# Multi-layer graph neural network forward pass with edge sums and graph attention

A Trainium2 kernel in raw Bass, and a series of changes to it. Each change is traced through the code, then its result is given.

The kernel prepares edge records by destination and by source, then runs the seven edge passes in `PASSES`. In a pass GpSimd gathers table rows from DRAM into a ring, the vector engine builds one-hot matrices, the tensor engine multiplies the two into PSUM banks 0 to 4, and the vector engine adds each product into a tile of `acc`. For `l0` and `l1` the next layer's work per tile is woven into the pass as slots, which use PSUM banks `BANK_T` and `BANK_P`; after the turns, `more_slots` either loops over `BY_TURNS` further slots or calls `skip` to add their semaphore counts, and then runs `TAIL` slots. The attention pass works in halves of five steps through `gat_halves`, with four ring slots and stages that run one to three halves ahead. Explicit semaphores carry every order between engines, and several of them receive a first count from a start-up memset.

## The inputs

The reference program's inputs, by name, type and shape:

~~~text
x: float32 [6250, 256]
src: int32 [100000]
dst: int32 [100000]
edge_type_2: int32 [100000]
L0_gnn_W_in: float32 [256, 256]
L0_gnn_b_in: float32 [256]
L0_gnn_W_agg: float32 [3, 256, 256]
L0_gnn_W_self: float32 [3, 256, 256]
L0_gnn_b_hid: float32 [3, 256]
L0_gnn_W_out: float32 [256, 256]
L0_gnn_b_out: float32 [256]
L1_gnn_W: float32 [256, 256]
L1_gnn_att_src: float32 [8, 32]
L1_gnn_att_dst: float32 [8, 32]
L1_gnn_bias: float32 [256]
L1_gnn_gamma: float32 [256]
L1_gnn_beta: float32 [256]
L2_gnn_W0: float32 [256, 256]
L2_gnn_b0: float32 [256]
L2_gnn_g0: float32 [256]
L2_gnn_beta0: float32 [256]
L2_gnn_W1: float32 [256, 256]
L2_gnn_b1: float32 [256]
L2_gnn_g1: float32 [256]
L2_gnn_beta1: float32 [256]
L3_gnn_W_rel: float32 [2, 256, 256]
L3_gnn_b_rel: float32 [2, 256]
L3_gnn_W_ih: float32 [1024, 256]
L3_gnn_b_ih: float32 [1024]
L3_gnn_b_hh: float32 [1024]
L3_gnn_W1: float32 [128, 256]
L3_gnn_b1: float32 [128]
L3_gnn_W2: float32 [128, 128]
L3_gnn_b2: float32 [128]
L3_gnn_W3: float32 [256, 128]
L3_gnn_b3: float32 [256]
~~~

## The kernel

This version passes the check below. Parts that the changes do not touch are left out, as marked.

~~~python
from contextlib import ExitStack
import concourse.bass as bass
from concourse import mybir
F32 = mybir.dt.float32
I32 = mybir.dt.int32
I16 = mybir.dt.int16
BF16 = mybir.dt.bfloat16
ALU = mybir.AluOpType
ACT = mybir.ActivationFunctionType
AX = mybir.AxisListType.X
P = 128
LN_EPS = 1e-5
SLOPE = 0.2
def build(nc, io, out):
    N, D = io["x"].shape
    E = io["src"].shape[0]
    HEADS, DH = io["L1_gnn_att_src"].shape
    T = -(-N // P)
    NP = T * P
    C = -(-E // P)
    EP = C * P
    STEPS = C + T - 1
    U = 10
    HALF = U // 2
    TURNS = STEPS // U
    assert TURNS * U == STEPS
    SB = -(-(STEPS + HALF) // P)
    B = 7
    K = T // B
    assert K * B == T
    GW = D + HEADS
    NODE = 14
    assert 2 * NP <= 1 << NODE
    LAST = N - (T - 1) * P
    H2 = D // 2
    Q = D // P
    ctx = ExitStack()
    with ctx:
        def sb(name, shape, dt=F32):
            return ctx.enter_context(nc.sbuf_tensor(name, shape, dt))
        sems = {}
        def sem(name):
            if name not in sems:
                sems[name] = ctx.enter_context(nc.semaphore(name))
            return sems[name]
        def dram(name, shape, dt=F32):
            return nc.dram_tensor(name, shape, dt).ap()
        BY_DST, BY_SRC = 0, 1
        recs = [dram("recs_by_dst", (C, P), I32), dram("recs_by_src", (C, P), I32)]
        tile_row_dram = dram("tile_row_dram", (2, SB, P), I16)
        SPARE = T
# ... lines 52 to 55 left out
        def tiled(ap):
            return ap.rearrange("(t p) c -> p t c", p=P)
# ... lines 58 to 63 left out
        HB = 8
# ... lines 65 to 126 left out
        SLOTS = 17
        SORT_TURNS = C // (2 * SLOTS)
# ... lines 129 to 146 left out
        psum = ctx.enter_context(nc.psum_tensor("psum", [P, 8, 512], F32))
        psT = psum[:, 0:4, :].rearrange("p b (f c) -> p (b f) c", c=P)
        BANKS = 4
        GB = HALF
        ps_oh = psum[:, 5:7, :].rearrange("p b (f c) -> p (b f) c", c=P)
        ps_log = psum[:, 7, 0:HALF * 2 * HEADS].rearrange("p (u h) -> p u h", u=HALF)
        LOADS = {
# ... lines 154 to 170 left out
        W, R, NLOADS = {}, {}, {}
# ... lines 172 to 190 left out
        def row(ph, name, n=D):
            return pbuf[:, R[ph, name]:R[ph, name] + n]
        def over_batch(ap):
            return ap.unsqueeze(1).broadcast_to([P, B, ap.shape[1]])
        def heads(ap):
            return ap.rearrange("p (h d) -> p h d", h=HEADS)
        block = ctx.enter_context(nc.Block())
        PASSES = ["in", "l0", "l1", "l2", "ga", "s0", "s1"]
        SLOT_PHASES = ["l0", "l1"]
        STORES = [0 if ph in SLOT_PHASES else K for ph in PASSES[:-1]] + [2 * K]
        STORED = {ph: 1 + sum(STORES[:g]) for g, ph in enumerate(PASSES)}
        ALL_STORED = {ph: STORED[ph] + n for ph, n in zip(PASSES, STORES)}
        ACC_READ = {ph: (ph + "_pre", T) for ph in PASSES if ph not in SLOT_PHASES} | {"ga": ("ga_x2", T)}
        ZEROED = [g for g, ph in enumerate(PASSES) if ph not in SLOT_PHASES]
        TABLE_OF = [tables[n] for n in (0, 1, 0, 0, 0, 1, 0)]
        TRANSPOSED = {"in": ["in_u", "in_tab"], "l2": ["l2_u", "l2_tab"],
                      "ga": ["ga_tab"], "s0": ["s0_tab"], "s1": ["s1_u0", "s1_v0", "s1_v1"],
                      "fi": ["fi_i", "fi_1", "fi_2", "fi_3"]}
        PRODUCTS = TRANSPOSED | {"s1": ["s1_u0", "s1_u1", "s1_v0", "s1_v1"], "fi": ["fi_i", "fi_g", "fi_o", "fi_1", "fi_2", "fi_3"]}
        TABLES = {ph: [ph + "_tab"] for ph in PASSES if ph != "s1" and ph not in SLOT_PHASES}
        NORMS = {"in": ["in"], "l2": ["l2"], "ga": ["ga"], "s0": ["s0"], "s1": ["s1", "s1b"]}
        LN_BIASED = {"in": ["in"], "l2": ["l2"], "ga": ["ga"], "s1": ["s1b"]}
        PRODUCT_UNITS = [u for names in PRODUCTS.values() for u in names]
        FREE = BANKS - 1
        def count(units, k, unit, items=1, j=None):
            before = 0
            for names in units.values():
# ... lines 218 to 221 left out
        ORDER = [BY_DST if ph in ("l2", "s1") else BY_SRC for ph in PASSES]
        GAT = PASSES.index("l2")
        HALVES, FIRST, FINAL = STEPS // HALF, 2, 4
        GAT_TURNS = (HALVES - FIRST - FINAL) // 4
        assert FIRST + 4 * GAT_TURNS + FINAL == HALVES
        ONEHOTS = [g * (STEPS + HALF) - (HALF if g > GAT else 0) for g in range(len(PASSES))]
        def filled(g, h):
            n = -(-(HALVES - h) // 4)
            return (TURNS * (g - (g > GAT)) if h < 2 else 0) + (n if g > GAT else 0)
        def slot_sem(r, u):
            return sem(f"gathered{r * HALF + u}") if r < 2 else sem(f"gathered_half{r}")
        def gat_halves(eng, half, tiles=None):
            def run(n0, count, at):
                got = tiles(n0, count) if tiles else None
                for m in range(count):
                    n = n0 + m
                    half(n, (at + m) % 4, *([got[m]] if tiles else []))
            run(0, FIRST, 0)
            with eng.Fori(0, GAT_TURNS) as i:
                run(i * 4 + FIRST, 4, FIRST)
            run(HALVES - FINAL, FINAL, HALVES - FINAL)
        TAIL = 3
        BY_TURNS = T - TAIL
        NS = TURNS + BY_TURNS + TAIL
        SLOT_T = {"l0": ["tab"], "l1": ["tab"]}
        SLOT_P = {"l0": ["tab"], "l1": ["tab"]}
        BANK_T, BANK_P = 5, 6
        def slot_count(units, ph, n, unit=None):
            names = units[ph] if units else [None]
            before = sum(len(units[p]) if units else 1 for p in SLOT_PHASES[:SLOT_PHASES.index(ph)]) * NS
            return n * len(names) + (before + names.index(unit) + 1)
        def more_slots(eng, reg, o, slot, skip, regs=None):
            eng.load([reg], left_row[0:1, o, 2 * T - 1:2 * T])
            with eng.If(eng.snap(reg) < BY_TURNS):
                with eng.Fori(0, BY_TURNS) as m:
                    if regs:
                        eng.load(regs, left_row[0:1, o, bass.ds(m * 2, 2)])
                    slot(m + TURNS, *([eng.snap(r, min_val=0, max_val=SPARE + n) for n, r in enumerate(regs)] if regs else [None, None]))
            with eng.Else():
                skip()
            for j in range(TAIL):
                slot(TURNS + BY_TURNS + j, BY_TURNS + j, BY_TURNS + j)
        def batches(eng, step):
            with eng.Fori(0, K - 1) as k:
                step(k, True)
            step(K - 1, False)
        @block.sync
        def _(sp):
# ... lines 270 to 281 left out
            def rows(ap, k, first=0):
                return tiled(ap)[:, bass.ds(k * B + first, B), :]
# ... lines 284 to 296 left out
            def chunk_ends(o):
                sp.dma_start(last_rec, recs[o][:, P - 1:P].rearrange("c o -> o c"), allow_slow_non_contiguous=True).then_inc(sem("last_rec"), 16)
            def step_tiles(o):
                sp.wait_ge(sem("tile_i"), o + 1)
# ... lines 301 to 315 left out
            def table_out(ph):
                def step(k, more):
                    sp.wait_ge(sem("taken_act"), count(TABLES, k, ph + "_tab", B))
                    sp.dma_start(rows(TABLE_OF[PASSES.index(ph)], k), tbuf[:, :, 0:D]).then_inc(sem("stored"), 16)
                return step
            def settled(ph):
                if ph in SLOT_PHASES:
                    sp.wait_ge(sem("slot_taken"), 1 + slot_count(SLOT_P, ph, NS - 1, SLOT_P[ph][-1]))
                    return
                sp.wait_ge(sem("stored"), 16 * ALL_STORED[ph])
                if ph != "s1":
                    sp.wait_ge(sem("taken_dve"), FREE + count(PRODUCTS, K - 1, ph + "_tab", B))
            slot_regs = [sp.alloc_register(f"sp_slot{n}") for n in range(2)]
            def slots_out(ph):
                g, s = PASSES.index(ph) - 1, SLOT_PHASES.index(ph)
                def out(n, tile, stored, at):
                    sp.wait_ge(sem("slot_rows"), slot_count(None, ph, n))
                    sp.dma_start(tiled(TABLE_OF[g + 1])[:, bass.ds(tile, 1), :], tbuf[:, 0:1, 0:D]).then_inc(sem(stored), 16)
                    sp.wait_ge(sem(stored), at)
                    sp.sem_inc(sem("slot_out"), 1)
                sp.wait_ge(sem("turn_row"), ORDER[g] + 1)
                with sp.Fori(0, TURNS) as i:
                    sp.load(slot_regs[0:1], turn_row[0:1, ORDER[g], bass.ds(i * (2 * HB) + HALF, 1)])
                    out(i, sp.snap(slot_regs[0], min_val=0, max_val=SPARE), "slot_stored", i * 16 + 16 * ((TURNS + TAIL) * s + 1))
                def slot(n, tile, _):
                    if isinstance(n, int):
                        out(n, tile, "slot_stored", 16 * ((TURNS + TAIL) * s + n - BY_TURNS + 1))
                    else:
                        out(n, tile, "left_stored", n * 16 + 16 * (BY_TURNS * s + 1 - TURNS))
                more_slots(sp, slot_regs[0], ORDER[g], slot, lambda: sp.sem_inc(sem("slot_out"), BY_TURNS), slot_regs)
            batches(sp, first)
            for h in range(2):
                sp.wait_ge(sem(f"scattered{h}"), 16 * SLOTS * SORT_TURNS)
            chunk_ends(BY_SRC)
            step_tiles(BY_SRC)
            for prev, ph in (("in", "l0"), ("l0", "l1")):
                settled(prev)
                load_params(ph)
                slots_out(ph)
            def l2(k, more):
                sp.wait_ge(sem("l2_res"), k + 1)
                sp.dma_start(rows(res, k), rb[:]).then_inc(sem("l2_rstored"), 16)
# ... lines 358 to 366 left out
            def ga_own(k, more):
                if more:
                    sp.wait_ge(sem("ga_self"), k + 1)
                    sp.dma_start(tbuf[:], rows(gat_table, k + 1)).then_inc(sem("ga_xh"), 16)
# ... lines 371 to 402 left out
            load_params("fi")
            sp.wait_ge(sem("summed"), GB + len(PASSES) * STEPS)
            done = sem("fi_params")
            sp.dma_start(wbuf[:, :, W1_AT:W1_AT + H2], io["L3_gnn_W1"].rearrange("(q p) n -> p q n", p=P)).then_inc(done, 16)
# ... lines 407 to 412 left out
            with sp.Fori(0, K - 1) as k:
                sp.wait_ge(sem("fi_y"), k + 1)
                sp.dma_start(out_t[:, bass.ds(k * B, B), :], tbuf[:, :, 0:D]).then_inc(sem("out_stored"), 16)
                sp.wait_ge(sem("out_stored"), k * 16 + 16)
                sp.dma_start(tbuf[:, :, 0:D], rows(res, k + 1)).then_inc(sem("fi_r"), 16)
# ... lines 418 to 422 left out
        def _(pool):
# ... lines 424 to 460 left out
            for g, ph in enumerate(PASSES):
# ... lines 462 to 468 left out
                if ph in SLOT_PHASES:
                    pool.wait_ge(sem("slot_out"), 1 + slot_count(None, ph, NS - 1))
                else:
                    pool.wait_ge(sem("stored"), 16 * ALL_STORED[ph])
                if g == GAT:
                    def gather(n, r):
                        pool.wait_ge(sem("idx_ready"), n + (HALVES * g + 1))
                        pool.reg_add(gat_puts[r], gat_puts[r], 1)
                        for u in range(HALF):
# ... lines 478 to 484 left out
                with pool.Fori(0, TURNS) as i:
                    for h in range(2):
                        pool.wait_ge(sem("idx_ready"), i * 2 + (HALVES * g + h + 1))
                        pool.reg_add(halves[h], halves[h], 1)
                        for u in range(h * HALF, (h + 1) * HALF):
                            nc.gpsimd.indirect_dma_start(
                                out=ring[:, u, 0:D], out_offset=None, in_=tab,
                                in_offset=bass.IndirectOffsetOnAxis(ap=idx_slot[:, u:u + 1], axis=0)).then_inc(sem(f"gathered{u}"), 16)
            pool.wait_ge(sem("idx_ready"), sum((pool.snap(r) for r in halves[1:] + gat_puts), pool.snap(halves[0])))
            pool.wait_ge(sem("sort_slots"), pool.snap(sorts[0]) + pool.snap(sorts[1]))
        @block.tensor
        def _(pe):
            regs = [pe.alloc_register(f"pe_tile{u}") for u in range(4 * HB)]
            def unit(k, unit, w, n, ready=None, src=hbuf, kt=Q, hT_of=None):
                def transposed(j):
# ... lines 500 to 504 left out
                    for q in range(kt):
                        last = nc.tensor.transpose(psum[:, j % BANKS, q * P:(q + 1) * P], src[:, j, q * P:(q + 1) * P], ident[:])
                    last.then_inc(sem("acts_T"), 1)
                def product(j):
                    pe.wait_ge(sem("acts_hT"), FREE + count(TRANSPOSED, k, hT_of or unit, B, j))
                    pe.wait_ge(sem("taken_dve"), count(PRODUCTS, k, unit, B, j))
                    for q in range(kt):
                        last = nc.tensor.matmul(psum[:, 4 + j % BANKS, 0:n], hT[:, j * Q + q, :], w(q),
                                                start=(q == 0), stop=(q == kt - 1))
                    last.then_inc(sem("product"), 1)
                for j in range(B):
                    if not hT_of:
# ... lines 517 to 520 left out
                    product(j)
            def cols(at, n):
                return lambda q: wbuf[:, q, at:at + n]
            def slot_T(ph, unit, ready, src, kt=Q):
                def f(n, *_):
                    pe.wait_ge(sem(ready), slot_count(None, ph, n))
                    pe.wait_ge(sem("slot_hT"), slot_count(SLOT_T, ph, n, unit))
                    for q in range(kt):
                        last = nc.tensor.transpose(psum[:, BANK_T, q * P:(q + 1) * P], src[:, q * P:(q + 1) * P], ident[:])
                    last.then_inc(sem("slot_T"), 1)
                return f
            def slot_P(ph, unit, w, cols_n, kt=Q, hT_of=None):
                def f(n, *_):
                    pe.wait_ge(sem("slot_hT"), 1 + slot_count(SLOT_T, ph, n, hT_of or unit))
                    pe.wait_ge(sem("slot_taken"), slot_count(SLOT_P, ph, n, unit))
                    for q in range(kt):
                        last = nc.tensor.matmul(psum[:, BANK_P, 0:cols_n], hT[:, q, :], w(q), start=(q == 0), stop=(q == kt - 1))
                    last.then_inc(sem("slot_P"), 1)
                return f
            def edge_pass(g, w, ph=None, slot={}):
                if ph:
                    pe.wait_ge(sem(ph + "_params"), 16 * NLOADS[ph])
                    pe.wait_ge(sem("turn_row"), ORDER[g] + 1)
                with pe.Fori(0, TURNS) as i:
                    for u in range(U):
                        if u in slot:
                            slot[u](i)
                        pe.wait_ge(sem(f"gathered{u}"), i * 16 + 16 * (filled(g, u // HALF) + 1))
                        pe.wait_ge(sem("onehot"), i * U + (ONEHOTS[g] + u + 1))
                        pe.wait_ge(sem("summed"), i * U + (STEPS * g + u + 1))
                        nc.tensor.matmul(psum[:, u % GB, 0:w], onehot[:, u, :], ring[:, u, 0:w],
                                         start=True, stop=True).then_inc(sem("mm"), 1)
                if ph:
                    def skip():
                        for at, name, units in ((510, "slot_T", SLOT_T), (511, "slot_P", SLOT_P)):
                            nc.tensor.matmul(psum[:, 7, at:at + 1], ident[:], ident[:, 0:1], start=True, stop=True).then_inc(sem(name), BY_TURNS * len(units[ph]))
                    def all_of(n, *tiles):
                        for u in sorted(slot):
                            slot[u](n, *tiles)
                    more_slots(pe, regs[0], ORDER[g], all_of, skip)
            HC = C // 2
            def chunk_bounds(o):
                pe.wait_ge(sem("bound_row"), o + 1)
                for b in range(2):
                    last = nc.tensor.matmul(psum[:, b, 0:HC], ones[0:1, :], bound_row[:, b * HC:(b + 1) * HC], start=True, stop=True)
                last.then_inc(sem("bound_mm"), 1)
            def step_tables(o):
                for a in range(2):
                    pe.wait_ge(sem("edge_f"), 2 * o + a + 1)
                    if a > 0:
                        pe.wait_ge(sem("edge_T_read"), 2 * o + 1)
                    for s in range(SB):
                        last = nc.tensor.transpose(psT[:, s, :], edge_f[:, a, s, :], ident[:])
                    last.then_inc(sem("edge_T"), 1)
                pe.wait_ge(sem("edge_T_read"), 2 * o + 2)
            pe.wait_ge(sem("consts"), 1)
            chunk_bounds(BY_DST)
            pe.wait_ge(sem("counts"), T)
            nc.tensor.matmul(psum[:, 2, 0:T], before, counts, start=True, stop=True)
            nc.tensor.matmul(psum[:, 3, 0:T], ones[:], counts, start=True, stop=True).then_inc(sem("count_mm"), 1)
            step_tables(BY_DST)
            pe.wait_ge(sem("in_params"), 16 * NLOADS["in"])
# ... lines 583 to 596 left out
            pe.wait_ge(sem("amax"), 1)
            nc.tensor.transpose(psum[0:HEADS, 0, 0:P], amax[:], ident[:]).then_inc(sem("amax_T"), 1)
            pe.wait_ge(sem("gdiag"), 1)
            nc.tensor.matmul(psum[:, 1, 0:HEADS], ones[0:HEADS, :], gdiag[:], start=True, stop=True).then_inc(sem("gmax_mm"), 1)
            g = GAT
            pe.wait_ge(sem("dst_tab"), 1)
            def onehots_T(n, r):
                pe.wait_ge(sem("onehot"), n * HALF + (ONEHOTS[g] + HALF))
                for v in range(HALF):
                    last = nc.tensor.transpose(ps_oh[:, v, :], onehot[:, r * HALF + v, :], ident[:])
                last.then_inc(sem("oh_T"), 1)
            def step_tiles(n, count):
                nc.tensor.load(regs[0:count * HB], turn_row[0:1, BY_DST, bass.ds(n * HB, count * HB)])
                return [regs[m * HB:m * HB + HALF] for m in range(count)]
            def logits(n, tiles):
                pe.wait_ge(sem("oh_t"), n + 1)
                if isinstance(n, int) and n == 0:
                    pass
                else:
                    pe.wait_ge(sem("z_less"), n)
                for v in range(HALF):
                    last = nc.tensor.matmul(ps_log[:, v, :], onehot_t[:, v, :],
                                            dst_tab[:, bass.ds(nc.tensor.snap(tiles[v], min_val=0, max_val=T - 1), 1), :].rearrange("p t h -> p (t h)"),
                                            start=True, stop=True)
                last.then_inc(sem("log_mm"), 1)
            def gat_half(n, r, tiles):
                ahead = not isinstance(n, int) or n + 2 < HALVES
                if ahead:
                    onehots_T(n + 2, (r + 2) % 4)
                for v in range(HALF):
                    pe.wait_ge(sem("msg"), n * HALF + (v + 1))
                    pe.wait_ge(sem("summed"), n * HALF + (STEPS * g + v + 1))
                    nc.tensor.matmul(psum[:, v, 0:GW], onehot[:, r * HALF + v, :], gat_ring[r][:, v, :],
                                     start=True, stop=True).then_inc(sem("mm"), 1)
                if ahead:
                    logits(n + 2, tiles)
            for n in range(2):
                onehots_T(n, n)
                logits(n, step_tiles(n, 1)[0])
            gat_halves(pe, gat_half, lambda n, count: step_tiles(n + 2, count) if not isinstance(n, int) or n + 2 + count <= HALVES else
                       step_tiles(n + 2, count - 2) + [None] * 2)
# ... lines 638 to 670 left out
        def _(act):
            def take_T(k, unit, kt=Q, table=None, n=D, also=None):
                def rows(j):
                    if j == 0:
                        act.wait_ge(sem("stored"), k * 16 + 16 * STORED[table])
                    act.wait_ge(sem("product"), count(PRODUCTS, k, unit, B, j))
                    nc.scalar.copy(tbuf[:, j, 0:n], psum[:, 4 + j % BANKS, 0:n]).then_inc(sem("taken_act"), 1)
# ... lines 678 to 686 left out
            def take_tab(k, ph, n=D, also=None):
                take_T(k, ph + "_tab", Q, ph, n, also)
            def ln_relu(k, ph, done):
# ... lines 690 to 692 left out
                for j in range(B):
                    nc.scalar.activation(hbuf[:, j, :], xb[:, j, :], ACT.Relu, bias=nmr[:, j:j + 1],
                                         scale=rstd[:, j:j + 1]).then_inc(sem(done), 1)
            def on_tiles(k, ready, to, of, func, done, n=D, tiles=range(B)):
                for j in tiles:
                    if ready in PRODUCT_UNITS:
# ... lines 699 to 702 left out
            def put_indices(i, h, g, idx):
                act.wait_ge(sem("mm"), i * U + (STEPS * g + (h + 1) * HALF))
                nc.scalar.copy(idx_slot[:, h * HALF:(h + 1) * HALF],
                               idx[:, bass.ds(i * U + h * HALF, HALF)]).then_inc(sem("idx_ready"), 1)
            def slot_take_T(ph, unit, kt=Q):
                def f(n, *_):
                    act.wait_ge(sem("slot_T"), slot_count(SLOT_T, ph, n, unit))
                    nc.scalar.copy(hT[:, 0:kt, :].rearrange("p q c -> p (q c)"), psum[:, BANK_T, 0:kt * P]).then_inc(sem("slot_hT"), 1)
                return f
            def slot_act(ph, ready, to, of, func, done):
                def f(n, *_):
                    act.wait_ge(sem(ready), slot_count(None, ph, n))
                    nc.scalar.activation(to, of, func).then_inc(sem(done), 1)
                return f
            def slot_table(ph, unit, w=D):
                def f(n, *_):
                    act.wait_ge(sem("slot_out"), slot_count(None, ph, n))
                    act.wait_ge(sem("slot_P"), slot_count(SLOT_P, ph, n, unit))
                    nc.scalar.copy(tbuf[:, 0, 0:w], psum[:, BANK_P, 0:w]).then_inc(sem("slot_rows"), 1)
                return f
            left = act.alloc_register("act_left")
            columns = iter(range(64))
            def edge_pass(g, idx, ph=None, slot=(), sems=()):
# ... lines 726 to 732 left out
                if ph:
                    def skip():
                        for name, times in sems:
                            at = next(columns)
                            nc.scalar.copy(act_carrier[:, at:at + 1], part[:]).then_inc(sem(name), BY_TURNS * times)
                    def all_of(n, *tiles):
                        for f in slot:
                            f(n, *tiles)
                    more_slots(act, left, ORDER[g], all_of, skip)
            def step_tables(o):
                for a, to in enumerate((idx_by_src if o == BY_SRC else idx_rel, node_loc[:, o, :])):
                    act.wait_ge(sem("edge_T"), 2 * o + a + 1)
                    for f in range(0, SB, 4):
                        n = min(4, SB - f)
                        last = nc.scalar.copy(to[:, f * P:(f + n) * P], psT[:, f:f + n, :].rearrange("p f c -> p (f c)"))
                    last.then_inc(sem("edge_T_read"), 1)
            step_tables(BY_DST)
            with act.Fori(0, K) as k:
# ... lines 751 to 760 left out
            def l2(k, more):
                take_T(k, "l2_u")
                ln_relu(k, "l2", "l2_ln_h")
                take_tab(k, "l2", GW, (lambda j: relu(k + 1, [j])) if more else None)
# ... lines 765 to 767 left out
            def gat_indices(n, r):
                if not isinstance(n, int) or n >= 4:
                    act.wait_ge(sem("mm"), n * HALF + (U + STEPS * g - 3 * HALF))
                nc.scalar.copy(idx_slot[:, r * HALF:(r + 1) * HALF],
                               idx_by_dst[:, bass.ds(n * HALF, HALF)]).then_inc(sem("idx_ready"), 1)
            def take_onehots(n):
                act.wait_ge(sem("oh_T"), n + 1)
                nc.scalar.copy(onehot_t[:, 0:4, :], ps_oh[:, 0:4, :])
                nc.scalar.copy(onehot_t[:, 4:HALF, :], ps_oh[:, 4:HALF, :]).then_inc(sem("oh_t"), 1)
            def weights(n, r):
                act.wait_ge(sem("z_less"), n + 1)
                nc.scalar.activation(z_under[:], zlog[:], ACT.Relu, scale=-1.0).then_inc(sem("z_under"), 1)
                act.wait_ge(sem("z_under"), n + 1)
                nc.scalar.activation(gat_ring[r][:, :, D:GW], z_under[:], ACT.Exp, scale=-1.0).then_inc(sem("edge_w"), 1)
            def gat_half(n, r):
                for ahead, f in ((3, lambda: gat_indices(n + 3, (r + 3) % 4)), (2, lambda: take_onehots(n + 2)),
                                 (1, lambda: weights(n + 1, (r + 1) % 4))):
                    if not isinstance(n, int) or n + ahead < HALVES:
                        f()
# ... lines 787 to 809 left out
            def ln_sqrt(k, ph):
                act.wait_ge(sem("ln_ve"), count(NORMS, k, ph))
                nc.scalar.activation(sd[:], mv[:, :, 1], ACT.Sqrt).then_inc(sem("ln_sd"), 1)
            def silu(k, ph, to):
                on_tiles(k, ph + "_n", to, xb, ACT.Silu, ph + "_silu")
            def s0(k, more):
                ln_sqrt(k, "s0")
                silu(k, "s0", hbuf)
                take_tab(k, "s0")
# ... lines 819 to 848 left out
        def _(dve):
            V = nc.vector
            regs = [dve.alloc_register(f"dve_tile{u}") for u in range(4 * HB)]
            def then(ins, name, value=1):
                ins.then_inc(sem(name), 1)
                dve.wait_ge(sem(name), value)
# ... lines 855 to 860 left out
            def once(ins):
                once_n[0] += 1
                then(ins, "dve_once", once_n[0])
            def tile_stats(j):
                V.bn_stats(st[:, j, :], xb[:, j, :]).then_inc(sem("ln_st"), 1)
# ... lines 866 to 874 left out
            def ln_stats(k, ph):
                for j in range(B):
                    tile_stats(j)
                ln_rstd(k, ph)
            def ln_bias(k, ph):
                V.scalar_tensor_tensor(out=nmr[:], in0=mv[:, :, 0], scalar=-1.0, in1=rstd[:], op0=ALU.mult,
                                       op1=ALU.mult).then_inc(sem("ln_bias"), 1)
# ... lines 882 to 890 left out
            def copied(to, of):
                return V.tensor_scalar(to, of, 1.0, None, op0=ALU.mult)
            def own_at(k, j):
                return own[:, bass.ds(k * B + j, 1), :].rearrange("p t c -> p (t c)")
            def mean_and_own(k, ph, tiles=range(B)):
                for j in tiles:
                    t = bass.ds(k * B + j, 1)
                    V.scalar_tensor_tensor(out=xb[:, j, :], in0=acc[:, t, 0:D].rearrange("p t c -> p (t c)"), scalar=rdeg[:, t],
                                           in1=own_at(k, j), op0=ALU.mult, op1=ALU.add).then_inc(sem(ph + "_pre"), 1)
            def make_onehot(g, step, u):
                V.tensor_scalar(onehot[:, u, :], iota_row[:], node_loc[:, ORDER[g], bass.ds(step, 1)], None,
                                op0=ALU.is_equal).then_inc(sem("onehot"), 1)
            def add_sums(step, g, bank, tile, w, wait=True):
                if wait:
                    dve.wait_ge(sem("mm"), step + (U + STEPS * g + 1))
                dve.wait_ge(sem("summed"), step + (GB + STEPS * g))
                a = acc[:, bass.ds(V.snap(tile, min_val=0, max_val=T - 1), 1), 0:w].rearrange("p t c -> p (t c)")
                V.tensor_tensor(a, a, psum[:, bank, 0:w], ALU.add).then_inc(sem("summed"), 1)
            def norms_done(g):
                for ph in NORMS.get(PASSES[g], ()):
                    dve.wait_ge(sem("ln_mv"), V.snap(norms[ph]))
                    n = list(norms).index(ph)
                    V.memset(carrier[:, n:n + 1], 0.0)
            def step_tiles(o, n, count):
                V.load(regs[0:count * HB], turn_row[0:1, o, bass.ds(n * HB, count * HB)])
                return [regs[m * HB:m * HB + HALF] for m in range(count)], regs[HALF:HALF + 2]
            def tile_of(buf, t):
                return buf[:, bass.ds(t, 1), :].rearrange("p t c -> p (t c)")
            def slot_pre(ph, g, degrees=False):
# ... lines 920 to 927 left out
                return f
            def slot_zero(ph):
                def f(n, r, w):
                    dve.wait_ge(sem("slot_pre"), slot_count(None, ph, n))
                    a = tile_of(acc.bitcast(I32), r)
                    V.tensor_scalar(a, a, 0, None, op0=ALU.bitwise_and).then_inc(sem("slot_zero"), 1)
                return f
            def slot_own(ph, unit, at, b):
                def f(n, r, w):
                    dve.wait_ge(sem("slot_rows"), slot_count(None, ph, n))
                    V.tensor_tensor(tile_of(own, w), psum[:, BANK_P, at:at + D], b, ALU.add).then_inc(sem("slot_taken"), 1)
                return f
            summed_at = [None]
            columns = iter(range(16, 64))
            def edge_pass(g, w, ph=None, slot={}, sems=()):
                norms_done(g)
                for u in range(HALF):
                    make_onehot(g, u, u)
                if g in ZEROED:
                    dve.wait_ge(sem("acc_zero"), ZEROED.index(g) + 1)
                else:
                    last = PASSES[g]
                    dve.wait_ge(sem("slot_zero"), slot_count(None, last, NS - 1))
                    dve.wait_ge(sem("slot_taken"), 1 + slot_count(SLOT_P, last, NS - 1, SLOT_P[last][-1]))
                if ph:
                    dve.wait_ge(sem(ph + "_params"), 16 * NLOADS[ph])
                with dve.Fori(0, TURNS) as i:
                    tiles, (r, w_to) = step_tiles(ORDER[g], i * 2, 2)
                    tiles = tiles[0] + tiles[1]
                    for u in range(U):
                        if u in slot:
                            summed_at[0] = i * U + (GB + STEPS * g + u)
                            slot[u](i, V.snap(r, min_val=0, max_val=SPARE), V.snap(w_to, min_val=0, max_val=SPARE + 1))
                        make_onehot(g, i * U + (u + HALF), (u + HALF) % U)
                        add_sums(i * U + u, g, u % GB, tiles[u], w)
                dve.wait_ge(sem("summed"), GB + STEPS * (g + 1))
                if ph:
                    summed_at[0] = GB + STEPS * (g + 1)
                    def skip():
                        for name, times in sems:
                            at = next(columns)
                            V.memset(carrier[:, at:at + 1], 0.0).then_inc(sem(name), BY_TURNS * times)
                    def all_of(n, *tiles):
                        for u in sorted(slot):
                            slot[u](n, *tiles)
                    more_slots(V, regs[0], ORDER[g], all_of, skip, regs[1:3])
            V.memset(edges[:, 0:2, :], NP - 1)
            V.memset(edges[:, 2, :], 0)
            V.memset(zrows, 0.0).then_inc(sem("pads_set"), 1)
            V.memset(all_ones, 1.0).then_inc(sem("acts_hT"), FREE)
            V.memset(turn_row[:], 0)
            V.memset(carrier[:, 8:9], 0.0).then_inc(sem("slot_hT"), 1)
            V.memset(carrier[:, 9:10], 0.0).then_inc(sem("slot_taken"), 1)
            V.memset(carrier[:, 10:11], 0.0).then_inc(sem("slot_out"), 1)
            V.memset(position, 0.0).then_inc(sem("taken_dve"), FREE)
            V.memset(ones[:], 1.0).then_inc(sem("mm"), U)
            V.memset(ring[:, :, D:D + 1], 1.0).then_inc(sem("summed"), GB)
            dve.wait_ge(sem("iota"), 4)
            V.tensor_scalar(ones_last[:], part[:].broadcast_to([P, P]), float(LAST), None, op0=ALU.is_lt)
            V.tensor_scalar(before, iota_row[:], part[:], None, op0=ALU.is_gt)
            V.tensor_scalar(ident[:], iota_row[:], part[:], None, op0=ALU.is_equal).then_inc(sem("consts"), 1)
            dve.wait_ge(sem("edges"), 16 * 9)
            src_sb, dst_sb, rel_sb = (edges[:, a, :] for a in range(3))
            def shifted(to, of, bits, op=ALU.logical_shift_left):
                once(V.tensor_scalar(to, of, bits, None, op0=op))
            shifted(rec_sb[BY_DST], dst_sb, NODE)
            once(V.scalar_tensor_tensor(out=rel_sb, in0=rel_sb, scalar=float(NP), in1=src_sb, op0=ALU.mult, op1=ALU.add))
            once(V.tensor_tensor(rec_sb[BY_DST], rec_sb[BY_DST], rel_sb, ALU.bitwise_or))
            shifted(rec_sb[BY_SRC], src_sb, NODE)
            once(V.tensor_tensor(rec_sb[BY_SRC], rec_sb[BY_SRC], dst_sb, ALU.bitwise_or))
# ... lines 998 to 1000 left out
            HC = C // 2
# ... lines 1002 to 1015 left out
            def step_tables(o):
# ... lines 1017 to 1021 left out
                for s in range(SB):
                    last = V.tensor_scalar(edge_f[:, 1, s, :], edge_i[:, s, :], tile_base[:, s:s + 1], None, op0=ALU.subtract)
                last.then_inc(sem("edge_f"), 1)
                dve.wait_ge(sem("edge_T_read"), 2 * o + 2)
            def turn_tables(o):
# ... lines 1027 to 1043 left out
                for e, tiles in enumerate((read, same)):
                    once(V.tensor_copy(turn_row[0:1, o, :].rearrange("p (t e) -> p t e", e=2 * HB)[:, :, HALF + e], tiles[:, 0:TURNS]))
                    once(V.tensor_copy(left_of[:, :, e], tiles[:, TURNS:n]))
                V.tensor_copy(left_row[0:1, o, 2 * T - 1:2 * T], done_t[:, TURNS:TURNS + 1]).then_inc(sem("turn_row"), 1)
                dve.wait_ge(sem("turn_row"), o + 1)
            step_chunks(BY_DST)
# ... lines 1050 to 1057 left out
            with dve.Fori(0, T) as t:
                then(V.tensor_scalar(is_tile, key_tile, iota_row[:, bass.ds(t, 1)], None, op0=ALU.is_equal), "is_tile", t + 1)
                V.tensor_tensor_scan(running, all_ones, is_tile, starts[:, bass.ds(t, 1)], op0=ALU.mult, op1=ALU.add).then_inc(sem("running"), 1)
                dve.wait_ge(sem("running"), t + 1)
                V.reg_add(sort_tiles, sort_tiles, 1)
                then(V.copy_predicated(position, is_tile, running), "position", t + 1)
            dve.wait_ge(sem("position"), V.snap(sort_tiles))
            V.tensor_scalar(pos_i, position, -1.0, None, op0=ALU.add).then_inc(sem("positions"), 1)
            step_tables(BY_DST)
# ... lines 1067 to 1069 left out
            def own_hid(ph):
                def f(k):
                    return lambda j, ps: V.tensor_tensor(own_at(k, j), ps[:, D:2 * D], row(ph, "b_hid"), ALU.add)
                return f
# ... lines 1074 to 1098 left out
            def logits(k):
                def f(j, ps):
                    t = bass.ds(k * B + j, 1)
                    copied(a_own[:, t, :].rearrange("p t h -> p (t h)"), ps[:, D:GW])
                    return copied(dst_tab[:, t, 0:HEADS].rearrange("p t h -> p (t h)"), ps[:, GW:GW + HEADS])
                return f
# ... lines 1105 to 1107 left out
                def stats(j):
                    if j > 0:
                        dve.wait_ge(sem("taken_dve"), FREE + count(PRODUCTS, k, "l2_u", B, j - 1))
                        tile_stats(j - 1)
# ... lines 1112 to 1123 left out
            once(V.tensor_reduce(gmax[:], psum[0:HEADS, 0, 0:P], axis=AX, op=ALU.max))
            V.tensor_scalar(gdiag[:], ident[0:HEADS, 0:HEADS], gmax[:], None, op0=ALU.mult).then_inc(sem("gdiag"), 1)
            dve.wait_ge(sem("gmax_mm"), 1)
            once(V.tensor_copy(gmax_b[:], psum[:, 1, 0:HEADS]))
            dmax = dst_tab[:, :, HEADS:2 * HEADS]
            dlog = dst_tab[:, :, 0:HEADS]
            once(V.tensor_tensor(dmax, dlog, gmax_b[:].unsqueeze(1).broadcast_to([P, T, HEADS]), ALU.add))
            V.scalar_tensor_tensor(out=dmax, in0=dmax, scalar=SLOPE, in1=dmax, op0=ALU.mult, op1=ALU.max).then_inc(sem("dst_tab"), 1)
            g = GAT
            norms_done(g)
            def gat_onehots(n, r):
                V.tensor_tensor(onehot[:, r * HALF:(r + 1) * HALF, :], iota_row[:].unsqueeze(1).broadcast_to([P, HALF, P]),
                                node_loc[:, BY_DST, bass.ds(n * HALF, HALF)].unsqueeze(2).broadcast_to([P, HALF, P]),
                                ALU.is_equal).then_inc(sem("onehot"), HALF)
            def gat_logits(n, r):
# ... lines 1139 to 1148 left out
                V.tensor_tensor(zlog[:], zlog2[:], ps_log[:, :, HEADS:2 * HEADS], ALU.subtract).then_inc(sem("z_less"), 1)
            def gat_half(n, r, tiles):
                first = isinstance(n, int) and n == 0
                dve.wait_ge(sem("edge_w"), n + 1)
                if not first:
                    dve.wait_ge(sem("mm"), n * HALF + (U + STEPS * g))
                for v in range(HALF):
                    if not first:
                        add_sums((n - 1) * HALF + v, g, v, tiles[v], GW, wait=False)
                    V.tensor_tensor(heads(gat_ring[r][:, v, 0:D]), heads(gat_ring[r][:, v, 0:D]),
                                    gat_ring[r][:, v, D:GW].unsqueeze(2).broadcast_to([P, HEADS, DH]), ALU.mult).then_inc(sem("msg"), 1)
                if not isinstance(n, int) or n + 1 < HALVES:
                    gat_logits(n + 1, (r + 1) % 4)
                if not isinstance(n, int) or n + 3 < HALVES:
                    gat_onehots(n + 3, (r + 3) % 4)
# ... lines 1164 to 1167 left out
            def last_tiles(n, count):
                if isinstance(n, int) and n == 0:
                    return [None] + step_tiles(BY_DST, 0, count - 1)[0]
                return step_tiles(BY_DST, n - 1, count)[0]
# ... lines 1172 to 1181 left out
            def by_head(ap):
                return ap.rearrange("p j (h d) -> p j h d", h=HEADS)
            def over_dim(ap):
                return ap.unsqueeze(3).broadcast_to([P, B, HEADS, DH])
# ... lines 1186 to 1197 left out
            def deviations(k):
                t = bass.ds(k * B, B)
                if not isinstance(k, int):
                    dve.wait_ge(sem("bv_rows"), k * B)
                V.tensor_tensor(xb[:], acc[:, t, 0:D], over_batch(bn_mean[:]), ALU.subtract).then_inc(sem("bv_dev"), 1)
# ... lines 1203 to 1218 left out
            def ga_residual(k):
                dve.wait_ge(sem("ga_r"), k * 16 + 16)
                then(V.tensor_tensor(rb[:], rb[:], over_batch(bn_b[:]), ALU.add), "ga_rb", k + 1)
# ... lines 1222 to 1224 left out
                def next_x2(j):
                    if j == 0:
                        dve.wait_ge(sem("ga_rstored"), k * 16 + 16)
                        ga_residual(k + 1)
                    ga_x2(k + 1, j)
# ... lines 1230 to 1236 left out
            def pre_stats(k, ph, j):
                mean_and_own(k, ph, [j])
                dve.wait_ge(sem(ph + "_pre"), k * B + (j + 1))
                tile_stats(j)
            def ln_affine(k, ph, j):
                n = k * B + (j + 1)
                then(V.tensor_scalar(xb[:, j, :], xb[:, j, :], mv[:, j, 0:1], rstd[:, j:j + 1], op0=ALU.subtract, op1=ALU.mult), "ln_hat", n + hats[ph])
                then(V.tensor_tensor(xb[:, j, :], xb[:, j, :], row(ph, "g"), ALU.mult), "ln_g", n + hats[ph])
                V.tensor_tensor(xb[:, j, :], xb[:, j, :], row(ph, "beta"), ALU.add).then_inc(sem(ph + "_n"), 1)
# ... lines 1246 to 1258 left out
            def x3_stats(k, j):
                n = k * B + (j + 1)
                dve.wait_ge(sem("s1_silu"), n)
                then(V.tensor_tensor(xb[:, j, :], xb[:, j, :], rb[:, j, :], ALU.add), "s1_x3", n)
                tile_stats(j)
# ... lines 1264 to 1294 left out
            def biased(to, at, n):
                return lambda j, ps: V.tensor_tensor(to[:, j, 0:n], ps[:, 0:n], pbuf[:, at:at + n], ALU.add)
            def sums(k, j):
                copied(hbuf2[:, j, :], acc[:, bass.ds(k * B + j, 1), 0:D].rearrange("p t c -> p (t c)")).then_inc(sem("fi_agg"), 1)
# ... lines 1299 to 1321 left out
_TRANSPOSED = ("L2_gnn_W0", "L2_gnn_W1", "L3_gnn_W_rel", "L3_gnn_W_ih", "L3_gnn_W1", "L3_gnn_W2", "L3_gnn_W3")
def kernel(**inputs):
# ... lines 1324 to 1329 left out
    for name, value in inputs.items():
# ... lines 1331 to 1335 left out
        io[name] = nc.dram_tensor("in_" + name, a.shape, _mybir.dt.from_np(a.dtype), kind="ExternalInput").ap()
    out = nc.dram_tensor("out_x", inputs["x"].shape, _mybir.dt.float32, kind="ExternalOutput").ap()
# ... lines 1338 to 1340 left out
~~~

## The check

Each version is built for the chip and then run in the instruction-level simulator with its race detector on. The run must end, and the outputs must be finite and agree with the reference within bounds. A version can fail by a data race (a PSUM bank conflict among them), a semaphore race, a deadlock, NaN or inf, wrong values, a read of memory that it has not written, or a refusal by the build. The simulator fills memory that was never written with NaN and refuses most reads of bytes that still belong to an earlier tile.

## Change 1, to the kernel above

~~~diff
--- before.py
+++ after.py
@@ -336,7 +336,7 @@
                 sp.wait_ge(sem("turn_row"), ORDER[g] + 1)
                 with sp.Fori(0, TURNS) as i:
                     sp.load(slot_regs[0:1], turn_row[0:1, ORDER[g], bass.ds(i * (2 * HB) + HALF, 1)])
-                    out(i, sp.snap(slot_regs[0], min_val=0, max_val=SPARE), "slot_stored", i * 16 + 16 * ((TURNS + TAIL) * s + 1))
+                    out(i, sp.snap(slot_regs[0]), "slot_stored", i * 16 + 16 * ((TURNS + TAIL) * s + 1))
                 def slot(n, tile, _):
                     if isinstance(n, int):
                         out(n, tile, "slot_stored", 16 * ((TURNS + TAIL) * s + n - BY_TURNS + 1))
@@ -552,8 +552,9 @@
                                          start=True, stop=True).then_inc(sem("mm"), 1)
                 if ph:
                     def skip():
-                        for at, name, units in ((510, "slot_T", SLOT_T), (511, "slot_P", SLOT_P)):
-                            nc.tensor.matmul(psum[:, 7, at:at + 1], ident[:], ident[:, 0:1], start=True, stop=True).then_inc(sem(name), BY_TURNS * len(units[ph]))
+                        for name, units in (("slot_T", SLOT_T), ("slot_P", SLOT_P)):
+                            nc.tensor.matmul(psum[:, BANK_T, 0:1], ident[:], ident[:, 0:1], start=True,
+                                             stop=True).then_inc(sem(name), BY_TURNS * len(units[ph]))
                     def all_of(n, *tiles):
                         for u in sorted(slot):
                             slot[u](n, *tiles)
@@ -616,7 +617,7 @@
                     pe.wait_ge(sem("z_less"), n)
                 for v in range(HALF):
                     last = nc.tensor.matmul(ps_log[:, v, :], onehot_t[:, v, :],
-                                            dst_tab[:, bass.ds(nc.tensor.snap(tiles[v], min_val=0, max_val=T - 1), 1), :].rearrange("p t h -> p (t h)"),
+                                            dst_tab[:, bass.ds(nc.tensor.snap(tiles[v]), 1), :].rearrange("p t h -> p (t h)"),
                                             start=True, stop=True)
                 last.then_inc(sem("log_mm"), 1)
             def gat_half(n, r, tiles):
~~~

The change drops the bounds from two `snap` calls and makes both matmuls of the tensor engine's `skip` write column 0 of `BANK_T`. Two things are to be checked: whether the unbounded registers are still accepted as indices into `TABLE_OF` and `dst_tab`, and whether `slot_take_T`'s last read of `psum[:, BANK_T]` is ordered before the matmuls in `skip`.

`sp.load` fills `slot_regs[0:1]` from `turn_row`, and the tensor engine's `step_tiles` loads `tiles[v]` from it; neither load changes. `more_slots` already calls `eng.snap(reg)` without a range. Both indices sit in `bass.ds` with size 1, so the extent is fixed at build and only the start is a runtime value, like the loop index in `own_at`. The same tiles are addressed.

`slot_take_T` increments `slot_hT` on its copy out of `BANK_T`, and the memset of `carrier[:, 8:9]` starts that semaphore at 1. In the last turn `slot_P` waits for `1 + slot_count(SLOT_T, ph, n, hT_of or unit)`, which counts that turn's copy, so the tensor engine is past the read before `skip`.

The two matmuls share column 0 on one engine, and the Trainium skill's page "PSUM — Partial Sum Buffer" states that PSUM writes land in issue order. The next `slot_take_T` needs one `slot_T` more than `skip` supplies; the tail's transpose gives it after overwriting column 0.

Verdict: it passes the check.

Result: the version passed the check.

## Change 2, to the kernel above

~~~diff
--- before.py
+++ after.py
@@ -947,7 +947,7 @@
                     dve.wait_ge(sem("acc_zero"), ZEROED.index(g) + 1)
                 else:
                     last = PASSES[g]
-                    dve.wait_ge(sem("slot_zero"), slot_count(None, last, NS - 1))
+                    dve.wait_ge(sem("slot_zero"), 1 + slot_count(None, last, NS - 1))
                     dve.wait_ge(sem("slot_taken"), 1 + slot_count(SLOT_P, last, NS - 1, SLOT_P[last][-1]))
                 if ph:
                     dve.wait_ge(sem(ph + "_params"), 16 * NLOADS[ph])
@@ -968,6 +968,7 @@
                             at = next(columns)
                             V.memset(carrier[:, at:at + 1], 0.0).then_inc(sem(name), BY_TURNS * times)
                     def all_of(n, *tiles):
+                        dve.wait_ge(sem("slot_zero"), slot_count(None, ph, n))
                         for u in sorted(slot):
                             slot[u](n, *tiles)
                     more_slots(V, regs[0], ORDER[g], all_of, skip, regs[1:3])
@@ -976,6 +977,7 @@
             V.memset(zrows, 0.0).then_inc(sem("pads_set"), 1)
             V.memset(all_ones, 1.0).then_inc(sem("acts_hT"), FREE)
             V.memset(turn_row[:], 0)
+            V.memset(carrier[:, 11:12], 0.0).then_inc(sem("slot_zero"), 1)
             V.memset(carrier[:, 8:9], 0.0).then_inc(sem("slot_hT"), 1)
             V.memset(carrier[:, 9:10], 0.0).then_inc(sem("slot_taken"), 1)
             V.memset(carrier[:, 10:11], 0.0).then_inc(sem("slot_out"), 1)
~~~

A start-up memset of `carrier[:, 11:12]` now increments `slot_zero` once, the wait at the start of `edge_pass` rises by one, and `all_of` gains a wait on `slot_zero`. Two things are to be checked: whether the count before slot `n` reaches `slot_count(None, ph, n)` without that slot's own increment, and whether every wait on `slot_zero` still stands for the same finished slots.

The new memset writes column 11 of `carrier`, apart from columns 8 to 10 of its neighbours and from the columns 16 to 63 that `skip` draws. It starts `slot_zero` at 1, and each slot adds one, so slot n of `l0` begins with n + 1. `slot_count(None, ph, n)` is n + 1 there, and in `l1` both sides carry `NS` more. The wait in `all_of` is met by the start-up count and the slots before n, without slot n's own part.

After `skip` has added `BY_TURNS`, the count is `1 + TURNS + BY_TURNS`, and the first tail slot asks for `TURNS + BY_TURNS + 1`. Each tail slot then supplies the count that the following one needs.

The wait in `edge_pass` is now `1 + slot_count(None, last, NS - 1)`, which is `NS + 1` after `l0` and `2 * NS + 1` after `l1`. The semaphore ends at exactly those values. The added one answers the start-up memset, so the wait still stands for all `NS` slots having cleared their tile of `acc`.

Verdict: it passes the check.

Result: the version passed the check.

## Change 3, to the kernel above

~~~diff
--- before.py
+++ after.py
@@ -947,7 +947,7 @@
                     dve.wait_ge(sem("acc_zero"), ZEROED.index(g) + 1)
                 else:
                     last = PASSES[g]
-                    dve.wait_ge(sem("slot_zero"), slot_count(None, last, NS - 1))
+                    dve.wait_ge(sem("slot_zero"), 1 + slot_count(None, last, NS - 1))
                     dve.wait_ge(sem("slot_taken"), 1 + slot_count(SLOT_P, last, NS - 1, SLOT_P[last][-1]))
                 if ph:
                     dve.wait_ge(sem(ph + "_params"), 16 * NLOADS[ph])
~~~

The wait on `slot_zero` before an edge pass outside `ZEROED` now asks for one more than `slot_count(None, last, NS - 1)`. Two things are to be checked: whether `slot_zero` receives that many increments before the vector engine reaches the wait, and whether the `slot_zero` and `slot_taken` counts, each with its added one, match how the two semaphores are started.

Each slot adds one to `slot_zero` through `V.tensor_scalar(a, a, 0, None, op0=ALU.bitwise_and)`, and `skip` adds `BY_TURNS` in place of that many slots. The slots of `l0` run during the pass with g = 0, as `g, s = PASSES.index(ph) - 1, SLOT_PHASES.index(ph)` shows. They leave the count at `NS`. The pass with g = 1 has `last = "l0"`, and `slot_count(None, last, NS - 1)` is `NS - 1 + 1 = NS`, so the changed wait asks for `NS + 1`.

`slot_taken` does begin at 1, from the memset of `carrier[:, 9:10]`, so its `1 + NS` is reached. The start-up memsets do the same for `slot_hT` and `slot_out`; `slot_zero` gets no such count.

The next increment of `slot_zero` belongs to slot 0 of `l1`, inside the `dve.Fori` of this same `edge_pass`, behind the wait. The vector engine waits for itself. Only `HALF`, five, one-hots of this pass exist, so the tensor engine cannot finish the first turn, and the kernel deadlocks.

Verdict: it deadlocks.

Result: the version deadlocked.

~~~text
DeadlockException: Deadlock detected!
simulate(): machine quiescent with 7 timeline(s) still parked — deadlock:
  Core 0: DVE waits for an instruction of its own.
  The program has branches, so an instruction said to be still to come may never run.
  Core 0: DVE is stuck at I-6843 (EventSemaphore, just after kernel.py:901): slot_zero (Sem241) is 132 and must be >= 133. DVE I-6941 (TensorScalarPtr, kernel.py:933) would add 1, but comes 25 instructions after this wait, on the same engine; 5 more instructions would add to it.
  Core 0: ACT is stuck at I-4601 (Activation, kernel.py:715): slot_pre (Sem215) is 132 and must be >= 133. DVE I-6869 (TensorScalarPtr, kernel.py:926) would add 1, but comes 9 instructions after I-6843, where DVE is stuck; 5 more instructions would add to it.
[cut]
~~~
